# A change to a kernel

A Trainium2 kernel in Tile for eight cores. Each change is traced through the code before it is run; then its result is given, and at the end why.

## The inputs

From the reference program:

~~~python
kernel_name = 'mk_sandwich_d1_jaxref_r8_140a74'
~~~

The reference program's inputs, by name, type and shape, before any split over the cores:

~~~text
L0_attn_x: bfloat16 [2, 1024, 128]
L0_attn_wq: bfloat16 [128, 1024]
L0_attn_wk_down: bfloat16 [128, 64]
L0_attn_wv_down: bfloat16 [128, 64]
L0_attn_wk_up: bfloat16 [32, 128]
L0_attn_wv_up: bfloat16 [32, 128]
L0_attn_wo: bfloat16 [1024, 128]
L0_ffn_gate_weight: bfloat16 [32, 128]
L0_ffn_gate_bias: bfloat16 [32]
L0_ffn_w_gate: bfloat16 [32, 128, 64]
L0_ffn_w_up: bfloat16 [32, 128, 64]
L0_ffn_w_down: bfloat16 [32, 64, 128]
L0_ffn_shared_w_gate: bfloat16 [128, 64]
L0_ffn_shared_w_up: bfloat16 [128, 64]
L0_ffn_shared_w_down: bfloat16 [64, 128]
L0_ffn_anchor_w_gate: bfloat16 [16, 128, 32]
L0_ffn_anchor_w_up: bfloat16 [16, 128, 32]
L0_ffn_anchor_w_down: bfloat16 [16, 32, 128]
~~~

## The kernel

This version passes the check below. Parts that the changes do not touch are left out, as marked.

~~~python
from concourse import mybir
A = mybir.AluOpType
F = mybir.ActivationFunctionType
ENG = mybir.EngineType
BF = mybir.dt.bfloat16
F32 = mybir.dt.float32
I32 = mybir.dt.int32
U32 = mybir.dt.uint32
BIG = 3.0e38
LO, HI = 1.0e-25, 1.0e25
EPS = 1e-5
FILL = 0.6
SWITCH = 109
LNSET = "natural_log_exp_and_others"
SILUSET = "silu_and_others"
HOP = {"pe": 190, "act": 150, "dve": 150, "pool": 80, "dma": 0}
SAME = {"pe": 0, "act": 145, "dve": 128, "pool": 100, "dma": 0}
WINDOW = {"pe": 60, "act": 120, "dve": 120, "pool": 500, "dma": 0}
class Plan:
    def __init__(self):
        self.ops = []
        self.writer = {}
        self.readers = {}
        self.cfg = []
    def op(self, eng, cost, fn, r=(), w=(), after=0, boost=0, cfg="full"):
        i = len(self.ops)
        self.cfg.append(cfg)
        deps = set()
        for k in r:
            if k in self.writer:
                deps.add(self.writer[k])
        for k in w:
            if k in self.writer:
                deps.add(self.writer[k])
            deps.update(self.readers.get(k, ()))
        for k in r:
            self.readers.setdefault(k, []).append(i)
        for k in w:
            self.writer[k] = i
            self.readers[k] = []
        choices = eng if isinstance(eng, dict) else {eng: cost}
        self.ops.append((choices, fn, sorted(deps), after, boost))
    def schedule(self):
        n = len(self.ops)
        users = [[] for _ in range(n)]
        for i, o in enumerate(self.ops):
            for d in o[2]:
                users[d].append(i)
        prio = [0.0] * n
        for i in reversed(range(n)):
            e = min(self.ops[i][0], key=self.ops[i][0].get)
            prio[i] = self.ops[i][0][e] + self.ops[i][4] + max([prio[u] + HOP[e] for u in users[i]], default=0)
        free = {e: 0.0 for e in HOP}
        done = {}
        left = [len(o[2]) for o in self.ops]
        ready = [i for i in range(n) if not left[i]]
        order = []
        shape = "full"
        while ready:
            cand = []
            for i in ready:
                ch, fn, deps, after, _ = self.ops[i]
                best = None
                for e, c in ch.items():
                    if e == "pe" and self.cfg[i].split(">")[0] != shape:
                        c = c + SWITCH
                    t = max([free[e], after] + [done[d][1] + (SAME[e] if done[d][0] == e else HOP[done[d][0]]) for d in deps])
                    if best is None or t + c < best[0]:
                        best = (t + c, t, e)
                cand.append((best[1], best[0], best[2], i))
            t0, _, e0, _ = min(cand)
            same = [c for c in cand if c[2] == e0 and c[0] <= t0 + WINDOW[e0]]
            t, end, e, i = max(same, key=lambda c: (prio[c[3]], -c[3]))
            free[e] = end
            if e == "pe":
                shape = self.cfg[i].split(">")[-1]
            done[i] = (e, end, t)
            order.append((t, i, e))
            ready.remove(i)
            for u in users[i]:
                left[u] -= 1
                if not left[u]:
                    ready.append(u)
        order.sort()
        return order, done
def input_shard_spec():
    return {"L0_attn_x": ("core_a", None, None)}
def kernel(tc, ins, outs):
    nc = tc.nc
    out = outs[0]
    V, S, G, T = nc.vector, nc.scalar, nc.gpsimd, nc.tensor
    p = {k.replace("L0_attn_", "").replace("L0_ffn_", ""): v for k, v in ins.items()}
    with tc.sbuf_pool(name="c", bufs=1) as cp, tc.psum_pool(name="ps", bufs=1) as pp:
        made = {}
        def ct(shape, dt, name):
            if name not in made:
                made[name] = cp.tile(shape, dt, name=name)
            return made[name]
        nbank = [0]
        def bank(b, shape, dt, name):
            nbank[0] += 1
            return pp.tile(shape, dt, name=f"{name}{nbank[0]}", offset=2048 * b)
# ... lines 103 to 113 left out
        biasb = ct([128, 32], BF, "biasb")
# ... lines 115 to 130 left out
        for t, nm in ((gw, "gate"), (uw, "up")):
            nc.sync.dma_start(out=t[:, 0:2048].rearrange("f (e i) -> f e i", e=32), in_=p["w_" + nm].rearrange("e h i -> h e i"))
        for t, nm in ((gw, "gate"), (uw, "up")):
            nc.sync.dma_start(out=t[:, 2048:2560].rearrange("f (e i) -> f e i", e=16), in_=p["anchor_w_" + nm].rearrange("e h i -> h e i"))
# ... lines 135 to 137 left out
        nc.sync.dma_start(out=wd[0:64, 20, :], in_=p["shared_w_down"][:, :])
        def chunk_cols(w_, c):
            if c < 16:
                return w_[:, 0:2048].rearrange("f (q c) -> f q c", c=16)[:, :, c]
            if c < 20:
                return w_[:, 2048:2560].rearrange("f (q c) -> f q c", c=4)[:, :, c - 16]
            return w_[:, 2560:2624]
        P = Plan()
        op = P.op
        ident = ct([128, 128], BF, "ident")
        zt = ct([128, 128], BF, "zt")
        cen = ct([128, 128], BF, "cen")
        dio = ct([128, 32], F32, "dio")
        mhalf = ct([128, 1], F32, "mhalf")
        epst = ct([128, 1], F32, "epst")
        vv = [ct([128, 4, 2, 34], BF, f"vv{h}") for h in range(2)]
        pdiag = [ct([128, 8, 128], BF, f"pdiag{d}") for d in range(4)]
        gs = [ct([128, 8], F32, f"gs{t}") for t in range(2)]
        ones = ct([128, 1], F32, "ones")
        V.memset(ones[:], 1.0)
        V.memset(zt[:], 0.0)
        V.memset(ident[:], 0.0)
        V.memset(epst[:], EPS)
        V.memset(cen[:], -1.0 / 128)
        V.memset(mhalf[:], -0.5)
        for d in range(1, 4):
            V.memset(pdiag[d][:, :, 0:32 * d], 0.0)
        G.iota(dio[:], pattern=[[-4, 32]], base=0, channel_multiplier=1, allow_small_or_imprecise_dtypes=True)
        G.affine_select(out=ident[:], in_=ident[:], compare_op=A.not_equal, fill=1.0, base=0, pattern=[[-1, 128]], channel_multiplier=1)
        G.affine_select(out=cen[:], in_=cen[:], compare_op=A.not_equal, fill=127.0 / 128, base=0, pattern=[[-1, 128]], channel_multiplier=1)
        for h in range(2):
            G.memset(vv[h][:, :, :, 32:33], 1.0)
            G.memset(gs[h][:, 4:8], -BIG)
        def load(name, t):
            op("dma", 1, lambda: None, w=[name], after=t)
        load("pid", 3650)
        load("ident", 1650)
        load("cen", 1900)
        load("x0", 2870)
        load("wq0", 3250)
        load("wq1", 3650)
        load("wku", 3950)
        load("wkd", 4250)
        load("x1", 5050)
        load("wvd", 4850)
        load("wvu", 5000)
        load("wo", 6500)
        load("gwn", 6600)
        load("biasb", 6700)
        load("gw", 14000)
        load("uw", 15000)
# ... lines 189 to 195 left out
        op("dve", 70, lambda: V.tensor_copy(jf[:], ji[:]), ["ji"], ["jf"])
        op("dve", 146, lambda: V.tensor_scalar(sel[:], dio[:], jf[:], None, A.is_equal), ["jf"], ["sel"])
        op("dve", 146, lambda: V.tensor_scalar(cap[:], dio[:], jf[:], None, A.is_le), ["jf"], ["cap"])
        op("dve", 146, lambda: V.tensor_scalar(msk[:], dio[:], jf[:], -1.0e30, A.is_gt, A.mult), ["jf"], ["msk"])
        def evac(dst, src, cost_dve, cost_act, r, w, only=None):
            ch = {"dve": cost_dve, "act": cost_act}
            if only:
                ch = {only: ch[only]}
            box = []
            def fn(e):
                (V.tensor_copy if e == "dve" else S.copy)(dst(), src())
            fn.engine = True
            op(ch, 0, fn, r, w)
        tl = {}
        def alloc(key, b, shape, dt):
            tl[key] = bank(b, shape, dt, key)
            return tl[key]
# ... lines 213 to 219 left out
        gwT = ct([128, 32], BF, "gwT")
        def mm_wqT(a):
            ps = alloc(f"wqT{a}", a, [128, 2, 128], F32)
            for h in range(2):
                T.matmul(ps[:, h, :], lhsT=wq[a // 2][:, 2 * (a % 2) + h, :], rhs=cen[:], start=True, stop=True)
# ... lines 225 to 227 left out
        def turn(key, b, src, n):
            ps = alloc(key, b, [128, n], BF)
            T.transpose(ps[:], src[:], ident[0:n, 0:n])
        op("pe", 27, lambda: turn("upk", 7, wku, 32), ["wku", "ident"], ["b7"], cfg="r32")
        evac(lambda: upk[:], lambda: tl["upk"][:], 81, 100, ["b7"], ["upk"])
        def mm_cen(key, b, src):
            ps = alloc(key, b, [128, 64], F32)
            T.matmul(ps[:], lhsT=cen[:], rhs=src[:], start=True, stop=True)
        op("pe", 60, lambda: mm_cen("wkc", 4, wkd), ["wkd", "cen"], ["b4"])
        evac(lambda: wkc[:], lambda: tl["wkc"][:], 130, 120, ["b4"], ["wkc"])
        def mm_wqk():
            ps = alloc("wqk", 7, [128, 4, 2, 32], F32)
            for h in range(8):
                T.matmul(ps[:, h % 4, h // 4, :], lhsT=wqT[h // 2][:, h % 2, :], rhs=upk[:], start=True, stop=True)
# ... lines 242 to 256 left out
        def mm_xT(h, b):
            ps = alloc(f"xT{h}", b, [128, 512], BF)
            for k in range(4):
                T.transpose(ps[:, 128 * k:128 * k + 128], (x[0] if h == 0 else xh)[:, k, :], ident[:])
        def mm_qx(h, b):
            ps = alloc(f"qx{h}", b, [128, 128], F32)
            for k in range(4):
                T.matmul(ps[:, 32 * k:32 * k + 32], lhsT=x[h][:, k, :], rhs=selr[h][:, k, :], start=True, stop=True)
        def mm_ql(h, b):
            ps = alloc(f"ql{h}", b, [128, 4, 128], F32)
            for i in range(4):
                for k in range(2):
                    T.matmul(ps[64 * k:64 * k + 64, i, :], lhsT=wqk[:, i, :], rhs=qx[h][:], start=True, stop=True, tile_position=(0, 64 * k))
        def mm_kT(h, b):
            ps = alloc(f"kT{h}", b, [128, 256], F32)
            for k in range(2):
                T.matmul(ps[64 * k:64 * k + 64, :], lhsT=wkc[:], rhs=xT[h][:, 256 * k:256 * k + 256], start=True, stop=True, tile_position=(0, 64 * k))
        def mm_v(h, b):
            ps = alloc(f"v{h}", b, [128, 4, 64], F32)
            for k in range(4):
                T.matmul(ps[:, k, :], lhsT=xT[h][:, 128 * k:128 * k + 128], rhs=wvc[:], start=True, stop=True)
        def v_scale(h):
            V.tensor_tensor(vv[h][:, :, :, 0:32], tl[f"v{h}"][:].rearrange("p k (a l) -> p k a l", a=2), rstd[h][:].unsqueeze(2).unsqueeze(3).to_broadcast([128, 4, 2, 32]), A.mult)
        def mm_xr(h, b):
            ps = alloc(f"xr{h}", b, [128, 128], F32)
            for k in range(4):
                T.matmul(ps[32 * k:32 * k + 32, :], lhsT=sel[:], rhs=x[h][:, k, :], start=True, stop=True, tile_position=(0, 32 * k))
        def aggr(h):
            for k in range(4):
                V.bn_aggr(out=mv4[h][:, k, :], in_=st4[h][:, k, :])
        xh = ct([128, 4, 128], BF, "xh")
        def x_side(h, bx, bq, bl, bk, bv):
            def turn_x():
                op("pe", 430 if h == 0 else 264, lambda: mm_xT(h, bx), [f"x{h}" if h == 0 else "xh", "ident"], [f"b{bx}"])
                evac(lambda: xT[h][:], lambda: tl[f"xT{h}"][:], 331, 478, [f"b{bx}"], [f"xT{h}"], only="dve" if h else None)
            def norm_x(k):
                op("dve", 163, lambda: V.tensor_scalar(xh[:, k, :], x[1][:, k, :], rstd[1][:, k:k + 1], None, A.mult), ["x1", "rstd1"], [f"xh{k}", "xh"])
            if h == 0:
                turn_x()
            for k in range(4):
                op("dve", 202, lambda k=k: V.bn_stats(out=st4[h][:, k, :], in_=x[h][:, k, :]), [f"x{h}"], [f"st4{h}{k}"])
            op("dve", 300, lambda: aggr(h), [f"st4{h}{k}" for k in range(4)], [f"mv4{h}"])
            op("act", 190, lambda: S.activation(lnv[h][:], mv4[h][:, :, 1], F.Ln, bias=epst[:]), [f"mv4{h}", "TAB"], [f"lnv{h}"])
            op("act", 97, lambda: S.activation(rstd[h][:], lnv[h][:], F.Exp, scale=-0.5), [f"lnv{h}", "TAB"], [f"rstd{h}"])
            op("dve", 202, lambda: V.tensor_tensor(selr[h][:], sel[:].unsqueeze(1).to_broadcast([128, 4, 32]), rstd[h][:].unsqueeze(2).to_broadcast([128, 4, 32]), A.mult), ["sel", f"rstd{h}"], [f"selr{h}"])
            op("pe", 95, lambda: mm_qx(h, bq), [f"x{h}", f"selr{h}"], [f"b{bq}"])
            evac(lambda: qx[h][:], lambda: tl[f"qx{h}"][:], 198, 158, [f"b{bq}"], [f"qx{h}"])
            op("pe", 230, lambda: mm_ql(h, bl), ["wqk", f"qx{h}"], [f"b{bl}"], cfg="c64")
            evac(lambda: qlat[h][:], lambda: tl[f"ql{h}"][:], 598, 478, [f"b{bl}"], [f"qlat{h}"], only="dve" if h else None)
            if h == 1:
                for k in range(4):
                    norm_x(k)
                turn_x()
            op("pe", 220 if h == 0 else 140, lambda: mm_kT(h, bk), ["wkc", f"xT{h}"], [f"b{bk}"], cfg="c64")
            evac(lambda: kT[h][:], lambda: tl[f"kT{h}"][:], 331, 264, [f"b{bk}"], [f"kT{h}"], only="dve" if h else None)
        def v_side(h, bv):
            op("pe", 135, lambda: mm_v(h, bv), [f"xT{h}", "wvc"], [f"b{bv}"])
            if h == 0:
                op("dve", 335, lambda: v_scale(h), [f"b{bv}", f"rstd{h}"], ["vv00", "vv01"])
            else:
                op("dve", 331, lambda: V.tensor_copy(vv[1][:, :, :, 0:32], tl["v1"][:].rearrange("p k (a l) -> p k a l", a=2)), [f"b{bv}"], ["vv10", "vv11"])
        steps = [(0, k) for k in range(4)] + [(1, k) for k in range(8)]
        pr = {}
        for t, kb in steps:
            pr[t, kb] = pdiag[kb - 4 * t] if kb >= 4 * t else ct([128, 8, 128], BF, f"pr{t}{kb}")
        def PE_MASK(t, d):
            return t == 1 and d == 3
        def dims(t, kb):
            d = kb - 4 * t
            q0 = max(0, 32 * d)
            return d, q0, 128 - q0
        def score(t, kb, b):
            d, q0, w = dims(t, kb)
            ps = alloc(f"s{t}{kb}", b, [128, 2, 512], F32)
            sv = ps[:, :, 0:4 * w].rearrange("p a (h q) -> p a h q", h=4)
            for kv in range(2):
                r = 64 * (kb % 4 // 2) + 32 * kv
                r = slice(r, r + 32)
                c = 128 * (kb % 2)
                T.matmul(sv[:, kv, :, :], lhsT=kT[kb // 4][r, c:c + 128], rhs=qlat[t][r, :, q0:128], start=True, stop=not (d >= 0 and PE_MASK(t, d)), skip_group_check=d >= 0)
            if d >= 0 and PE_MASK(t, d):
                for kv in range(2):
                    T.matmul(sv[:, kv, :, 0:32], lhsT=ident[:], rhs=msk[:].unsqueeze(1).to_broadcast([128, 4, 32]), start=False, stop=True, skip_group_check=True)
        def expo(t, kb):
            d, q0, w = dims(t, kb)
            ps = tl[f"s{t}{kb}"]
            dst = pr[t, kb][:].rearrange("p (a h) q -> p a h q", a=2)
            sc = rstd[0][:, kb:kb + 1] if kb < 4 else 1.0
            if w == 128:
                S.activation(dst.rearrange("p a h q -> p a (h q)"), ps[:], F.Exp, scale=sc)
            else:
                S.activation(dst[:, :, :, q0:128], ps[:, :, 0:4 * w].rearrange("p a (h q) -> p a h q", a=2, h=4), F.Exp, scale=sc)
        def mask(t, kb, e):
            d, q0, w = dims(t, kb)
            p_ = pr[t, kb]
            (V if e == "dve" else G).tensor_tensor(p_[:, :, q0:q0 + 32], p_[:, :, q0:q0 + 32], cap[:].unsqueeze(1).to_broadcast([128, 8, 32]), A.mult)
        def mix(t, kb):
            if kb == 0:
                alloc(f"acc{t}", 4, [128, 8, 33], F32)
            for h in range(8):
                T.matmul(tl[f"acc{t}"][:, h, :], lhsT=pr[t, kb][:, h, :], rhs=vv[kb // 4][:, kb % 4, h // 4, 0:33],
                         start=kb == 0 and h == 0, stop=kb == 4 * t + 3, skip_group_check=True)
        def attend(i):
            t, kb = steps[i]
            d, q0, w = dims(t, kb)
            b = 2 * (i % 2)
            pm = d >= 0 and PE_MASK(t, d)
            prk = f"pd{d}" if d >= 0 else f"pr{t}{kb}"
            op("pe", 2.05 * w + (240 if pm else 0), lambda: score(t, kb, b), [f"kT{kb // 4}", f"qlat{t}"] + (["msk", "ident"] if pm else []), [f"b{b}", f"b{b + 1}"], cfg="row>full" if pm else "row")
            op("act", (144 if kb < 4 else 51) + 6.67 * w, lambda: expo(t, kb), [f"b{b}", f"b{b + 1}", "rstd0", "TAB"], [prk])
            if d >= 0 and not pm:
                def fn(e):
                    mask(t, kb, e)
                fn.engine = True
                op({"pool": 625, "dve": 202}, 0, fn, [prk, "cap"], [prk])
            op("pe", 205, lambda: mix(t, kb), [prk, f"vv{kb // 4}0", f"vv{kb // 4}1"] + (["b4"] if kb else []), ["b4"])
        def stats(t, nm, src, key, bankkey, act=False):
            s6 = ct([128, 6], F32, f"s6{nm}{t}")
            mv = ct([128, 2], F32, f"mv{nm}{t}")
            ve = ct([128, 1], F32, f"ve{nm}{t}")
            r = ct([128, 1], F32, f"r{nm}{t}")
            op("dve", 200, lambda: V.bn_stats(out=s6[:], in_=src()), [bankkey], [f"s6{nm}{t}"])
            op("dve", 75, lambda: V.bn_aggr(out=mv[:], in_=s6[:]), [f"s6{nm}{t}"], [f"mv{nm}{t}"])
            if act:
                op("act", 190, lambda: S.activation(ve[:], mv[:, 1:2], F.Ln, bias=epst[:]), [f"mv{nm}{t}", "TAB3"], [f"ve{nm}{t}"])
                op("act", 97, lambda: S.activation(r[:], ve[:], F.Exp, scale=-0.5), [f"ve{nm}{t}", "TAB3"], [f"r{nm}{t}"])
                return mv, r
            op("dve", 70, lambda: V.tensor_scalar(ve[:], mv[:, 1:2], EPS, None, A.add), [f"mv{nm}{t}"], [f"ve{nm}{t}"])
            op("pool", 505, lambda: G.tensor_tensor(r[:], ve[:], mhalf[:], A.pow), [f"ve{nm}{t}"], [f"r{nm}{t}"])
            return mv, r
        xnT = [ct([128, 128], BF, f"xnT{t}") for t in range(2)]
        x1c = [ct([128, 128], F32, f"x1c{t}") for t in range(2)]
        rec = ct([128, 2, 8], F32, "rec")
        def chain(t, guarded=False):
            yn = ct([128, 8, 32], BF, f"yn{t}")
            yT = ct([128, 2, 128], BF, f"yT{t}")
            x1 = ct([128, 128], F32, f"x1{t}")
            mr = ct([128, 1], F32, f"mr{t}")
            xn = ct([128, 128], BF, f"xn{t}")
            a = f"acc{t}"
            if not guarded:
                op("dve", 115, lambda: V.reciprocal(rec[:, t, :], tl[a][:, :, 32]), ["b4"], [f"rec{t}"])
                op("dve", 335, lambda: V.tensor_tensor(yn[:], tl[a][:, :, 0:32], rec[:, t, :].unsqueeze(2).to_broadcast([128, 8, 32]), A.mult), ["b4", f"rec{t}"], [f"yn{t}"])
            def mm_yT():
                ps = alloc(f"yT{t}", 7, [128, 2, 128], BF)
                for kv in range(2):
                    T.transpose(ps[:, kv, :], yn[:, 4 * kv:4 * kv + 4, :].rearrange("q h l -> q (h l)"), ident[:])
            op("pe", 130, mm_yT, [f"yn{t}"], ["b7"])
            evac(lambda: yT[:], lambda: tl[f"yT{t}"][:], 198, 260, ["b7"], [f"yT{t}"])
            def mm_at():
                ps = alloc(f"at{t}", 7, [128, 128], F32)
                for kv in range(2):
                    T.matmul(ps[:], lhsT=yT[:, kv, :], rhs=wvo[:, kv, :], start=kv == 0, stop=kv == 1)
            op("pe", 130, mm_at, [f"yT{t}", "wvo"], ["b7"])
            mv, r = stats(t, "a", lambda: tl[f"at{t}"][:], f"at{t}", "b7")
            cov, c2, va, vb, r2 = (ct([128, 1], F32, f"{s_}{t}") for s_ in ("cov", "c2", "va", "vb", "rb"))
            junk = ct([128, 128], F32, f"junk{t}")
            op("dve", 202, lambda: V.scalar_tensor_tensor(junk[:], tl[f"at{t}"][:], 2.0 / 128, xc[t][:], A.mult, A.mult, accum_out=cov[:]), ["b7", f"xc{t}"], [f"cov{t}"])
            op("dve", 130, lambda: V.scalar_tensor_tensor(va[:], mv[:, 1:2], r[:], cov[:], A.mult, A.add), [f"mva{t}", f"ra{t}", f"cov{t}"], [f"va{t}"])
            op("dve", 130, lambda: V.scalar_tensor_tensor(vb[:], va[:], r[:], xve[t][:], A.mult, A.add), [f"va{t}", f"ra{t}", f"xve{t}"], [f"vb{t}"])
            op("pool", 505, lambda: G.tensor_tensor(r2[:], vb[:], mhalf[:], A.pow), [f"vb{t}"], [f"rb{t}"])
            op("dve", 263, lambda: V.scalar_tensor_tensor(x1[:], tl[f"at{t}"][:], r[:], xc[t][:], A.mult, A.add), ["b7", f"ra{t}", f"xc{t}"], [f"x1{t}"])
            op("dve", 70, lambda: V.tensor_tensor(mr[:], mv[:, 0:1], r[:], A.mult), [f"mva{t}", f"ra{t}"], [f"mr{t}"])
            op("dve", 256, lambda: V.tensor_scalar(xn[:], x1[:], mr[:], r2[:], A.subtract, A.mult), [f"x1{t}", f"mr{t}", f"rb{t}"], [f"xn{t}"])
            op("dve", 70, lambda: V.tensor_tensor(c2[:], xmv[t][:, 0:1], mr[:], A.subtract), [f"mr{t}", f"xmv{t}"], [f"c2{t}"])
            op("pool", 574, lambda: G.tensor_scalar(x1c[t][:], x1[:], c2[:], None, A.add), [f"x1{t}", f"c2{t}"], [f"x1c{t}"])
            def mm_xn():
                ps = alloc(f"xnT{t}", 7, [128, 128], BF)
                T.transpose(ps[:], xn[:], ident[:])
            op("pe", 70, mm_xn, [f"xn{t}"], ["b7"])
            evac(lambda: xnT[t][:], lambda: tl[f"xnT{t}"][:], 131, 158, ["b7"], [f"xnT{t}"])
        cwb = [ct([128, 2, 128], BF, f"cwb{t}") for t in range(2)]
        def route(t, rb, between=None):
            rk = f"b{rb}"
            def n(s):
                return f"{s}{t}"
            th, s2, wsel, oh = (ct([128, 32], F32, n(s)) for s in ("th", "s2", "wsel", "oh"))
            sc = ct([128, 4, 8], F32, n("sc"))
            sc2 = ct([128, 4, 8], F32, n("sc2"))
            scf = sc[:].rearrange("p a b -> p (a b)")
            scg = sc2[:].rearrange("p a b -> p (a b)")
            top = ct([128, 4, 8], F32, n("top"))
            g8, t8 = ct([128, 8], F32, n("g8")), ct([128, 8], F32, n("t8"))
            pen = ct([128, 4], F32, n("pen"))
            wsum, wsc, rw = (ct([128, 1], F32, n(s)) for s in ("wsum", "wsc", "rw"))
            cw = ct([128, 32, 4], BF, n("cw"))
            cwa = ct([128, 16, 8], BF, n("cwa"))
            lgk = n("lg")
            def mm_lg():
                ps = alloc(lgk, rb, [128, 32], F32)
                T.matmul(ps[:], lhsT=xnT[t][:], rhs=gwT[:], start=True, stop=True)
            if t == 0:
                P.last_fill = mm_lg
            op("pe", 60, mm_lg, [n("xnT"), "gwT"], [rk])
            op("act", 78, lambda: S.activation(th[:], tl[lgk][:], F.Tanh, scale=0.5), [rk, "TAB2"], [n("th")])
            op("dve", 102, lambda: V.scalar_tensor_tensor(scf, th[:], 0.5, biasb[:], A.mult, A.add), [n("th"), "biasb"], [n("sc")])
            op("pool", 177, lambda: G.tensor_scalar(s2[:], th[:], 0.5, 0.5, A.mult, A.add), [n("th")], [n("s2")])
            def tops4():
                for g in range(4):
                    V.max(out=top[:, g, :], in_=sc[:, g, :])
            op("dve", 308, tops4, [n("sc")], [n("top")])
            op("dve", 73, lambda: V.tensor_tensor(gs[t][:, 0:4], top[:, :, 0], top[:, :, 1], A.add), [n("top")], [n("gs")])
            op("dve", 77, lambda: V.max(out=g8[:], in_=gs[t][:]), [n("gs")], [n("g8")])
            op("dve", 131, lambda: V.tensor_scalar(pen[:], gs[t][:, 0:4], g8[:, 1:2], -BIG, A.is_lt, A.mult), [n("g8")], [n("pen")])
            op("dve", 102, lambda: V.tensor_tensor(sc2[:], sc[:], pen[:].unsqueeze(2).to_broadcast([128, 4, 8]), A.add), [n("pen"), n("sc")], [n("sc2")])
            op("dve", 102, lambda: V.max(out=t8[:], in_=scg), [n("sc2")], [n("t8")])
            op("dve", 163, lambda: V.scalar_tensor_tensor(wsel[:], scg, t8[:, 5:6], s2[:], A.is_ge, A.mult, accum_out=wsum[:]), [n("t8"), n("sc2"), n("s2")], [n("wsel"), n("wsum")])
            op("dve", 146, lambda: V.tensor_scalar(oh[:], scg, t8[:, 0:1], 0.1, A.is_ge, A.mult), [n("t8"), n("sc2")], [n("oh")])
            op("dve", 70, lambda: V.tensor_scalar(wsc[:], wsum[:], 1e-20, 5.0, A.add, A.mult), [n("wsum")], [n("wsc")])
            op("dve", 75, lambda: V.reciprocal(rw[:], wsc[:]), [n("wsc")], [n("rw")])
            ohp = oh[:].rearrange("p (l two) -> p l two", two=2)
            op("pool", 400, lambda: G.tensor_tensor(cwa[:], ohp[:, :, 0:1].to_broadcast([128, 16, 8]), ohp[:, :, 1:2].to_broadcast([128, 16, 8]), A.add), [n("oh")], [n("cwa")])
            op("dve", 240, lambda: V.tensor_scalar(cw[:], wsel[:].unsqueeze(2).to_broadcast([128, 32, 4]), rw[:], None, A.mult), [n("wsel"), n("rw")], [n("cw")])
            def mm_cb():
                ps = alloc(n("cb"), rb, [128, 2, 128], F32)
                T.matmul(ps[:, 0, :], lhsT=cw[:].rearrange("t e r -> t (e r)"), rhs=ident[:], start=True, stop=True)
                T.matmul(ps[:, 1, :], lhsT=cwa[:].rearrange("t e r -> t (e r)"), rhs=ident[:], start=True, stop=True)
            if between:
                between()
            op("pe", 132, mm_cb, [n("cw"), n("cwa")], [rk])
            evac(lambda: cwb[t][:], lambda: tl[n("cb")][:], 331, 264, [rk], [n("cwb")])
        def size(g):
            return (128, 4, 512) if g < 5 else (64, 1, 128)
        sg = {(t, g): ct([128, 512], BF, f"sg{t}{g}") for t in range(2) for g in range(6)}
        npair = [0]
        PAIRS = ((0, 1), (2, 3), (4, 5))
        def hidden(t, g, cast=False, cw_eng=("dve", "pool")):
            m, n, N = size(g)
            bg, bu = PAIRS[npair[0] % 3]
            npair[0] += 1
            a = sg[t, g][0:m, 0:N]
            key = f"sg{t}{g}"
            def mm(nm, b, w_):
                ps = alloc(f"{nm}{t}{g}", b, [128, 512], F32)
                for c in range(n):
                    T.matmul(ps[0:m, 128 * c:128 * c + 128], lhsT=chunk_cols(w_, 4 * g + c), rhs=xnT[t][:], start=True, stop=True)
            op("pe", 66 * n, lambda: mm("g", bg, gw), [f"xnT{t}", "gw"], [f"b{bg}"])
            op("pe", 66 * n, lambda: mm("u", bu, uw), [f"xnT{t}", "uw"], [f"b{bu}"])
            op("act", 40 + 0.86 * N, lambda: S.activation(a, tl[f"g{t}{g}"][0:m, 0:N], F.Silu), [f"b{bg}", "TAB2"], [key])
            if cast:
                u_ = ct([128, 512], BF, f"uc{t}{g}")
                op("act", 40 + 0.86 * N, lambda: S.copy(u_[0:m, 0:N], tl[f"u{t}{g}"][0:m, 0:N]), [f"b{bu}"], [f"uc{t}{g}"])
                def mul(e):
                    (V if e == "dve" else G).tensor_tensor(a, a, u_[0:m, 0:N], A.mult)
                mul.engine = True
                op({"dve": 0.52 * N + 70, "pool": 2.16 * N}, 0, mul, [key, f"uc{t}{g}"], [key])
            else:
                op("dve", 1.05 * N + 65, lambda: V.tensor_tensor(a, a, tl[f"u{t}{g}"][0:m, 0:N], A.mult), [key, f"b{bu}"], [key])
        def weigh(t, g, eng=None):
            key = f"sg{t}{g}"
            ch = {"dve": 335, "pool": 1107}
            if eng:
                ch = {eng: ch[eng]}
            def fn(e):
                a3 = sg[t, g][:].rearrange("p (c t) -> p c t", c=4)
                (V if e == "dve" else G).tensor_tensor(a3, a3, cwb[t][:, g // 4, :].unsqueeze(1).to_broadcast([128, 4, 128]), A.mult)
            fn.engine = True
            op(ch, 0, fn, [key, f"cwb{t}"], [key])
        def down(t, g, first, last, b):
            m, n, N = size(g)
            def fn():
                if first:
                    alloc(f"o{t}", b, [128, 128], F32)
                for c in range(n):
                    T.matmul(tl[f"o{t}"][:], lhsT=sg[t, g][0:m, 128 * c:128 * c + 128], rhs=wd[0:m, 4 * g + c, :],
                             start=first and c == 0, stop=last and c == n - 1)
            op("pe", 66 * n, fn, [f"sg{t}{g}", "wd"] + ([] if first else [f"b{b}"]), [f"b{b}"])
        res = [ct([128, 128], BF, f"res{t}") for t in range(2)]
        def fin(t, b, act):
            oc = ct([128, 128], F32, f"oc{t}")
            mv3, r3 = stats(t, "c", lambda: tl[f"o{t}"][:], f"o{t}", f"b{b}", act=act)
            op("dve", 256, lambda: V.tensor_scalar(oc[:], tl[f"o{t}"][:], mv3[:, 0:1], None, A.subtract), [f"b{b}", f"mvc{t}"], [f"oc{t}"])
            op("dve", 263, lambda: V.scalar_tensor_tensor(res[t][:], oc[:], r3[:], x1c[t][:], A.mult, A.add), [f"oc{t}", f"rc{t}", f"x1c{t}"], [f"res{t}"])
        x_side(0, 5, 4, 3, 2, 5)
        op("pe", 33, lambda: mm_cen("wvc", 4, wvd), ["wvd", "cen"], ["b4"])
        evac(lambda: wvc[:], lambda: tl["wvc"][:], 130, 120, ["b4"], ["wvc"])
        v_side(0, 5)
        attend(0)
        attend(1)
# ... lines 536 to 539 left out
        def residual(h):
            op("pe", 70, lambda: mm_xr(h, 5), ["sel", f"x{h}"], ["b5"], cfg="col")
            op("dve", 200, lambda: V.bn_stats(out=xs6[h][:], in_=tl[f"xr{h}"][:]), ["b5"], [f"xs6{h}"])
            op("dve", 75, lambda: V.bn_aggr(out=xmv[h][:], in_=xs6[h][:]), [f"xs6{h}"], [f"xmv{h}"])
            op("dve", 258, lambda: V.tensor_scalar(xc[h][:], tl[f"xr{h}"][:], xmv[h][:, 0:1], None, A.subtract), ["b5", f"xmv{h}"], [f"xc{h}"])
            op("dve", 70, lambda: V.tensor_scalar(xve[h][:], xmv[h][:, 1:2], EPS, None, A.add), [f"xmv{h}"], [f"xve{h}"])
        residual(0)
        op("pe", 16, lambda: turn("upv", 7, wvu, 32), ["wvu", "ident"], ["b7"], cfg="r32")
        evac(lambda: upv[:], lambda: tl["upv"][:], 81, 100, ["b7"], ["upv"], only="dve")
        def mm_wvo():
            ps = alloc("wvo", 5, [128, 2, 128], F32)
            for h in range(4):
                T.matmul(ps[32 * h:32 * h + 32, :, :], lhsT=upv[:], rhs=wo[:, h::4, :], start=True, stop=True, tile_position=(0, 32 * h))
        op("pe", 160, mm_wvo, ["upv", "wo"], ["b5"], cfg="col")
        evac(lambda: wvo[:], lambda: tl["wvo"][:], 331, 264, ["b5"], ["wvo"], only="dve")
        op("pe", 16, lambda: turn("gwT", 5, gwn, 32), ["gwn", "ident"], ["b5"], cfg="r32")
        evac(lambda: gwT[:], lambda: tl["gwT"][:], 81, 100, ["b5"], ["gwT"], only="dve")
        residual(1)
        chain(0)
        for i in range(4, 12):
            attend(i)
        op("act", 1283, lambda: S.preload_act_table_set(SILUSET), [], ["TAB", "TAB2"])
        chain(1)
        recc = ct([128, 2, 8], F32, "recc")
        okj = ct([128, 2, 8], F32, "okj")
        okc = ct([128, 1], F32, "okc")
        oki = ct([1, 1], I32, "oki")
        def mm_ok():
            ps = alloc("ok", 6, [1, 1], F32)
            T.matmul(ps[:], lhsT=okc[:], rhs=ones[:], start=True, stop=True)
        def count_ok():
            op("pool", 177, lambda: G.tensor_scalar(recc[:], rec[:], LO, HI, A.max, A.min), ["rec0", "rec1"], ["recc"])
            op("dve", 102, lambda: V.scalar_tensor_tensor(okj[:], recc[:], 1.0, rec[:], A.mult, A.is_equal, accum_out=okc[:]), ["recc", "rec0", "rec1"], ["okc"])
            op("pe", 60, mm_ok, ["okc"], ["b6"])
            op("dve", 70, lambda: V.tensor_copy(oki[:], tl["ok"][:]), ["b6"], ["oki"])
        route(0, 6, count_ok)
        CAST0 = (1, 4)
        CAST1 = (0, 1, 2, 3)
        for g in range(6):
            hidden(0, g, g in CAST0)
        for g in range(5):
            weigh(0, g)
        route(1, 7)
        for g in range(6):
            hidden(1, g, g in CAST1)
        for i, g in enumerate((5, 0, 1, 2, 3, 4)):
            down(0, g, i == 0, i == 5, 6)
        fin(0, 6, False)
        for g in range(5):
            weigh(1, g)
        for i, g in enumerate((5, 0, 1, 2, 3, 4)):
            down(1, g, i == 0, i == 5, 7)
        op("act", 1283, lambda: S.preload_act_table_set(LNSET), [], ["TAB2", "TAB3"])
        fin(1, 7, True)
        order, done = P.schedule()
        with tc.manual_schedule(engines={ENG.PE, ENG.Activation, ENG.DVE, ENG.Pool}):
            warm = bank(6, [128, 128], F32, "warm")
            def fill(n):
                for _ in range(n):
                    T.matmul(warm[:], lhsT=zt[:], rhs=zt[:], start=True, stop=True)
            fill(22)
            pe = [o for o in order if o[2] == "pe"]
            gap = {pe[k][1]: pe[k + 1][0] - done[pe[k][1]][1] for k in range(len(pe) - 1)}
            filling = True
            for t_, i, e in order:
                fn = P.ops[i][1]
                filling = filling and fn is not P.last_fill
                fn(e) if getattr(fn, "engine", False) else fn()
                if filling and gap.get(i, 0) > 150:
                    fill(int((gap[i] - 60) * (0.9 if t_ < 8000 else FILL) / 60))
        def guarded_attention(t):
            K = 512 * (t + 1)
# ... lines 612 to 617 left out
            yn = ct([128, 8, 32], BF, f"yn{t}")
            G.iota(past[:, 0:K], pattern=[[1, K]], base=-512 * t, channel_multiplier=-4, allow_small_or_imprecise_dtypes=True)
            V.tensor_scalar(past[:, 0:K], past[:, 0:K], jf[:], -1.0e30, A.is_gt, A.mult)
            for h in range(8):
                kv, i = h // 4, h % 4
                for c in range(2 * t + 2):
                    r = 64 * (c % 2) + 32 * kv
                    ps = bank(c, [128, 256], F32, "gs")
                    T.matmul(ps[:], lhsT=qlat[t][r:r + 32, i, :], rhs=(kTn if c < 2 else kT[1])[r:r + 32, :], start=True, stop=True)
                    V.tensor_tensor(sm[:, 256 * c:256 * c + 256], ps[:], past[:, 256 * c:256 * c + 256], A.add)
# ... lines 628 to 631 left out
                for kb in range(4 * t + 4):
                    T.transpose(pst[:, 128 * kb:128 * kb + 128], pq[:, 128 * kb:128 * kb + 128], ident[:])
                V.tensor_copy(pT[:, 0:K], pst[:, 0:K])
                pa = bank(4, [128, 33], F32, "ga")
                for kb in range(4 * t + 4):
                    T.matmul(pa[:], lhsT=pT[:, 128 * kb:128 * kb + 128], rhs=vv[kb // 4][:, kb % 4, kv, 0:33], start=kb == 0, stop=kb == 4 * t + 3)
                V.reciprocal(rl[:], pa[:, 32:33])
                V.tensor_scalar(yn[:, h, :], pa[:, 0:32], rl[:], None, A.mult)
        engines = [ENG.PE, ENG.Activation, ENG.DVE, ENG.Pool]
        good = nc.values_load(oki[0:1, 0:1], engines=engines, min_val=0, max_val=2048)
        with tc.If(good < 2048):
# ... lines 643 to 645 left out
            for k in range(4):
                V.tensor_scalar(xf[:, k, :], x[0][:, k, :], rstd[0][:, k:k + 1], None, A.mult)
            ps = bank(0, [128, 512], BF, "gx")
            for k in range(4):
                T.transpose(ps[:, 128 * k:128 * k + 128], xf[:, k, :], ident[:])
            V.tensor_copy(xT[0][:], ps[:])
            mm_kT(0, 1)
            V.tensor_copy(kTn[:], tl["kT0"][:])
            guarded_attention(0)
            guarded_attention(1)
            S.preload_act_table_set(SILUSET)
            P = Plan()
            op = P.op
            for t in range(2):
                chain(t, True)
                route(t, 6 + t)
                for g in range(6):
                    hidden(t, g)
                for g in range(5):
                    weigh(t, g, "dve")
                for g in range(6):
                    down(t, g, g == 0, g == 5, 6 + t)
                fin(t, 6 + t, False)
            for ch, fn, _, _, _ in P.ops:
                fn("dve" if "dve" in ch else "act") if getattr(fn, "engine", False) else fn()
        every = [ct([128, 8, 128], BF, f"every{t}") for t in range(2)]
        outv = out.rearrange("b (t p j) f -> t p b j f", t=2, p=128, j=4)
        with tc.collective(replica_groups=[list(range(8))], shared_outs=[every[0][:], every[1][:]], sems=2) as cc:
# ... lines 674 to 678 left out
~~~

## The check

Each version is built for the chip and then run in the instruction-level simulator with its race detector on. The run must end, and the outputs must be finite and agree with the reference within bounds. A version can fail by a data race, a semaphore race, a deadlock, NaN or inf, wrong values, a read of memory that it has not written, or a refusal by the build. The simulator fills memory that was never written with NaN and refuses most reads of bytes that still belong to an earlier tile. Tile gives a tile its slot at its first write; tiles of one tag take their slots in the order in which the code first writes them, while other ready work may be reordered; a deadlock over slots is found when the kernel is built.

## Change 1, to the kernel above

~~~diff
--- before.py
+++ after.py
@@ -7,6 +7,7 @@
 I32 = mybir.dt.int32
 U32 = mybir.dt.uint32
 BIG = 3.0e38
+NT = 1
 LO, HI = 1.0e-25, 1.0e25
 EPS = 1e-5
 FILL = 0.6
@@ -152,7 +153,7 @@
         epst = ct([128, 1], F32, "epst")
         vv = [ct([128, 4, 2, 34], BF, f"vv{h}") for h in range(2)]
         pdiag = [ct([128, 8, 128], BF, f"pdiag{d}") for d in range(4)]
-        gs = [ct([128, 8], F32, f"gs{t}") for t in range(2)]
+        gs = [ct([128, 2, 8], F32, f"gs{t}") for t in range(2)]
         ones = ct([128, 1], F32, "ones")
         V.memset(ones[:], 1.0)
         V.memset(zt[:], 0.0)
@@ -167,9 +168,22 @@
         G.affine_select(out=cen[:], in_=cen[:], compare_op=A.not_equal, fill=127.0 / 128, base=0, pattern=[[-1, 128]], channel_multiplier=1)
         for h in range(2):
             G.memset(vv[h][:, :, :, 32:33], 1.0)
-            G.memset(gs[h][:, 4:8], -BIG)
+            G.memset(gs[h][:, :, 4:8], -BIG)
+        spread = [[ct([128, 128], BF, f"spread{k}{a}") for a in range(2)] for k in range(NT)]
+        part = ct([128, 128], BF, "part")
+        def band(t, first, width, value):
+            G.memset(t[:], value)
+            G.affine_select(out=t[:], in_=t[:], compare_op=A.is_ge, fill=0.0, base=width * first, pattern=[[1, 128]], channel_multiplier=-width)
+            G.affine_select(out=t[:], in_=t[:], compare_op=A.is_ge, fill=0.0, base=width - 1 - width * first, pattern=[[-1, 128]], channel_multiplier=width)
+        for k in range(NT):
+            band(spread[k][0], 64 * k, 4, 1.0)
+            band(spread[k][1], 64 * k + 32, 8, 0.1)
+            band(part, 64 * k + 48, 8, 0.1)
+            G.tensor_tensor(spread[k][1][:], spread[k][1][:], part[:], A.add)
         def load(name, t):
             op("dma", 1, lambda: None, w=[name], after=t)
+        for t in range(2):
+            V.memset(ct([128, 2, 64], BF, f"cwm{t}")[:], 0.0)
         load("pid", 3650)
         load("ident", 1650)
         load("cen", 1900)
@@ -315,6 +329,11 @@
                 op("dve", 335, lambda: v_scale(h), [f"b{bv}", f"rstd{h}"], ["vv00", "vv01"])
             else:
                 op("dve", 331, lambda: V.tensor_copy(vv[1][:, :, :, 0:32], tl["v1"][:].rearrange("p k (a l) -> p k a l", a=2)), [f"b{bv}"], ["vv10", "vv11"])
+        warm = bank(6, [128, 128], F32, "warm")
+        def fill(n):
+            for _ in range(n):
+                T.matmul(warm[:], lhsT=zt[:], rhs=zt[:], start=True, stop=True)
+        FILLS = (2, 2, 1, 1, 3, 3, 3, 3, 3, 2, 1, 0)
         steps = [(0, k) for k in range(4)] + [(1, k) for k in range(8)]
         pr = {}
         for t, kb in steps:
@@ -369,7 +388,10 @@
                     mask(t, kb, e)
                 fn.engine = True
                 op({"pool": 625, "dve": 202}, 0, fn, [prk, "cap"], [prk])
-            op("pe", 205, lambda: mix(t, kb), [prk, f"vv{kb // 4}0", f"vv{kb // 4}1"] + (["b4"] if kb else []), ["b4"])
+            op("pe", 205, lambda: mix(t, kb), [prk, f"vv{kb // 4}0", f"vv{kb // 4}1", f"fl{i - 2}"] + (["b4"] if kb else []), ["b4", f"mix{i}"])
+            n = FILLS[i]
+            if n:
+                op("pe", 66 * n, lambda: fill(n), [f"mix{i}"], [f"fl{i}"])
         def stats(t, nm, src, key, bankkey, act=False):
             s6 = ct([128, 6], F32, f"s6{nm}{t}")
             mv = ct([128, 2], F32, f"mv{nm}{t}")
@@ -426,55 +448,73 @@
             op("pe", 70, mm_xn, [f"xn{t}"], ["b7"])
             evac(lambda: xnT[t][:], lambda: tl[f"xnT{t}"][:], 131, 158, ["b7"], [f"xnT{t}"])
         cwb = [ct([128, 2, 128], BF, f"cwb{t}") for t in range(2)]
-        def route(t, rb, between=None):
+        def route(ts, rb, between=None):
             rk = f"b{rb}"
+            m = len(ts)
+            t0 = "".join(map(str, ts))
             def n(s):
-                return f"{s}{t}"
-            th, s2, wsel, oh = (ct([128, 32], F32, n(s)) for s in ("th", "s2", "wsel", "oh"))
-            sc = ct([128, 4, 8], F32, n("sc"))
-            sc2 = ct([128, 4, 8], F32, n("sc2"))
-            scf = sc[:].rearrange("p a b -> p (a b)")
-            scg = sc2[:].rearrange("p a b -> p (a b)")
-            top = ct([128, 4, 8], F32, n("top"))
-            g8, t8 = ct([128, 8], F32, n("g8")), ct([128, 8], F32, n("t8"))
-            pen = ct([128, 4], F32, n("pen"))
-            wsum, wsc, rw = (ct([128, 1], F32, n(s)) for s in ("wsum", "wsc", "rw"))
-            cw = ct([128, 32, 4], BF, n("cw"))
-            cwa = ct([128, 16, 8], BF, n("cwa"))
+                return f"{s}{t0}"
+            th, s2, sc, sc2, wsel = (ct([128, m, 32], F32, n(s)) for s in ("th", "s2", "sc", "sc2", "wsel"))
+            top = ct([128, m, 4, 8], F32, n("top"))
+            g8, t8 = ct([128, m, 8], F32, n("g8")), ct([128, m, 8], F32, n("t8"))
+            lt = ct([128, m, 4], F32, n("lt"))
+            wsum, wsc, rw = (ct([128, m], F32, n(s)) for s in ("wsum", "wsc", "rw"))
+            cwT = ct([128, 128], BF, n("cwT"))
+            cwm = ct([128, 2, 64], BF, n("cwm"))
             lgk = n("lg")
             def mm_lg():
-                ps = alloc(lgk, rb, [128, 32], F32)
-                T.matmul(ps[:], lhsT=xnT[t][:], rhs=gwT[:], start=True, stop=True)
-            if t == 0:
-                P.last_fill = mm_lg
-            op("pe", 60, mm_lg, [n("xnT"), "gwT"], [rk])
-            op("act", 78, lambda: S.activation(th[:], tl[lgk][:], F.Tanh, scale=0.5), [rk, "TAB2"], [n("th")])
-            op("dve", 102, lambda: V.scalar_tensor_tensor(scf, th[:], 0.5, biasb[:], A.mult, A.add), [n("th"), "biasb"], [n("sc")])
-            op("pool", 177, lambda: G.tensor_scalar(s2[:], th[:], 0.5, 0.5, A.mult, A.add), [n("th")], [n("s2")])
-            def tops4():
-                for g in range(4):
-                    V.max(out=top[:, g, :], in_=sc[:, g, :])
-            op("dve", 308, tops4, [n("sc")], [n("top")])
-            op("dve", 73, lambda: V.tensor_tensor(gs[t][:, 0:4], top[:, :, 0], top[:, :, 1], A.add), [n("top")], [n("gs")])
-            op("dve", 77, lambda: V.max(out=g8[:], in_=gs[t][:]), [n("gs")], [n("g8")])
-            op("dve", 131, lambda: V.tensor_scalar(pen[:], gs[t][:, 0:4], g8[:, 1:2], -BIG, A.is_lt, A.mult), [n("g8")], [n("pen")])
-            op("dve", 102, lambda: V.tensor_tensor(sc2[:], sc[:], pen[:].unsqueeze(2).to_broadcast([128, 4, 8]), A.add), [n("pen"), n("sc")], [n("sc2")])
-            op("dve", 102, lambda: V.max(out=t8[:], in_=scg), [n("sc2")], [n("t8")])
-            op("dve", 163, lambda: V.scalar_tensor_tensor(wsel[:], scg, t8[:, 5:6], s2[:], A.is_ge, A.mult, accum_out=wsum[:]), [n("t8"), n("sc2"), n("s2")], [n("wsel"), n("wsum")])
-            op("dve", 146, lambda: V.tensor_scalar(oh[:], scg, t8[:, 0:1], 0.1, A.is_ge, A.mult), [n("t8"), n("sc2")], [n("oh")])
+                ps = alloc(lgk, rb, [128, m, 32], F32)
+                for k, t in enumerate(ts):
+                    T.matmul(ps[:, k, :], lhsT=xnT[t][:], rhs=gwT[:], start=True, stop=True)
+            def mm_T():
+                ps = alloc(n("cT"), rb, [128, 128], BF)
+                T.transpose(ps[:], cwm[:].rearrange("p a b -> p (a b)"), ident[:])
+            def mm_cb():
+                ps = alloc(n("cb"), rb, [128, m, 2, 128], F32)
+                for k in range(m):
+                    for a in range(2):
+                        T.matmul(ps[:, k, a, :], lhsT=spread[k][a][:], rhs=cwT[:], start=True, stop=True)
+            def bias():
+                return biasb[:].unsqueeze(1).to_broadcast([128, m, 32])
+            def per_token(ap, w_):
+                return ap.to_broadcast([128, m, w_])
+            def tops():
+                for k in range(m):
+                    for g in range(4):
+                        V.max(out=top[:, k, g, :], in_=sc[:, k, 8 * g:8 * g + 8])
+            def max_g8():
+                for k in range(m):
+                    V.max(out=g8[:, k, :], in_=gs[ts[0]][:, k, :])
+            def max_t8():
+                for k in range(m):
+                    V.max(out=t8[:, k, :], in_=sc2[:, k, :])
+            def weights():
+                for k in range(m):
+                    V.scalar_tensor_tensor(wsel[:, k, :], sc2[:, k, :], t8[:, k, 5:6], s2[:, k, :], A.is_ge, A.mult, accum_out=wsum[:, k:k + 1])
+            gst = gs[ts[0]]
+            w1 = 70 + 32 * m
+            op("pe", 25 + 25 * m, mm_lg, [f"xnT{t}" for t in ts] + ["gwT"], [rk])
+            op("act", 50 + 27 * m, lambda: S.activation(th[:], tl[lgk][:], F.Tanh, scale=0.5), [rk, "TAB2"], [n("th")])
+            op("dve", w1, lambda: V.scalar_tensor_tensor(sc[:], th[:], 0.5, bias(), A.mult, A.add), [n("th"), "biasb"], [n("sc")])
+            op("pool", 100 + 77 * m, lambda: G.tensor_scalar(s2[:], th[:], 0.5, 0.5, A.mult, A.add), [n("th")], [n("s2")])
+            op("dve", 308 * m, tops, [n("sc")], [n("top")])
+            op("dve", 68 + 4 * m, lambda: V.tensor_tensor(gst[:, 0:m, 0:4], top[:, :, :, 0], top[:, :, :, 1], A.add), [n("top")], [n("gs")])
+            op("dve", 77 * m, max_g8, [n("gs")], [n("g8")])
+            op("dve", 68 + 4 * m, lambda: V.tensor_tensor(lt[:], gst[:, 0:m, 0:4], per_token(g8[:, :, 1:2], 4), A.is_lt), [n("g8")], [n("lt")])
+            op("dve", w1, lambda: V.scalar_tensor_tensor(sc2[:].rearrange("p m (g e) -> p (m g) e", g=4), lt[:].rearrange("p m g -> p (m g)").unsqueeze(2).to_broadcast([128, 4 * m, 8]), -BIG, sc[:].rearrange("p m (g e) -> p (m g) e", g=4), A.mult, A.add), [n("lt"), n("sc")], [n("sc2")])
+            op("dve", 102 * m, max_t8, [n("sc2")], [n("t8")])
+            op("dve", 163 * m, weights, [n("t8"), n("sc2"), n("s2")], [n("wsel"), n("wsum")])
+            op("dve", w1, lambda: V.tensor_tensor(cwm[:, 0:m, 32:64].rearrange("p m (w l) -> p m l w", w=2), sc2[:].rearrange("p m (l w) -> p m l w", w=2), t8[:, :, 0:1].unsqueeze(3).to_broadcast([128, m, 16, 2]), A.is_ge), [n("t8"), n("sc2")], [n("cwm1")])
             op("dve", 70, lambda: V.tensor_scalar(wsc[:], wsum[:], 1e-20, 5.0, A.add, A.mult), [n("wsum")], [n("wsc")])
             op("dve", 75, lambda: V.reciprocal(rw[:], wsc[:]), [n("wsc")], [n("rw")])
-            ohp = oh[:].rearrange("p (l two) -> p l two", two=2)
-            op("pool", 400, lambda: G.tensor_tensor(cwa[:], ohp[:, :, 0:1].to_broadcast([128, 16, 8]), ohp[:, :, 1:2].to_broadcast([128, 16, 8]), A.add), [n("oh")], [n("cwa")])
-            op("dve", 240, lambda: V.tensor_scalar(cw[:], wsel[:].unsqueeze(2).to_broadcast([128, 32, 4]), rw[:], None, A.mult), [n("wsel"), n("rw")], [n("cw")])
-            def mm_cb():
-                ps = alloc(n("cb"), rb, [128, 2, 128], F32)
-                T.matmul(ps[:, 0, :], lhsT=cw[:].rearrange("t e r -> t (e r)"), rhs=ident[:], start=True, stop=True)
-                T.matmul(ps[:, 1, :], lhsT=cwa[:].rearrange("t e r -> t (e r)"), rhs=ident[:], start=True, stop=True)
+            op("dve", w1, lambda: V.tensor_tensor(cwm[:, 0:m, 0:32], wsel[:], per_token(rw[:].unsqueeze(2), 32), A.mult), [n("wsel"), n("rw")], [n("cwm0")])
             if between:
                 between()
-            op("pe", 132, mm_cb, [n("cw"), n("cwa")], [rk])
-            evac(lambda: cwb[t][:], lambda: tl[n("cb")][:], 331, 264, [rk], [n("cwb")])
+            op("pe", 70, mm_T, [n("cwm0"), n("cwm1")], [rk])
+            evac(lambda: cwT[:], lambda: tl[n("cT")][:], 131, 158, [rk], [n("cwT")])
+            op("pe", 132 * m, mm_cb, [n("cwT")], [rk])
+            for k, t in enumerate(ts):
+                evac(lambda t=t: cwb[t][:], lambda k=k: tl[n("cb")][:, k, :, :], 331, 264, [rk], [f"cwb{t}"])
         def size(g):
             return (128, 4, 512) if g < 5 else (64, 1, 128)
         sg = {(t, g): ct([128, 512], BF, f"sg{t}{g}") for t in range(2) for g in range(6)}
@@ -520,6 +560,8 @@
                 for c in range(n):
                     T.matmul(tl[f"o{t}"][:], lhsT=sg[t, g][0:m, 128 * c:128 * c + 128], rhs=wd[0:m, 4 * g + c, :],
                              start=first and c == 0, stop=last and c == n - 1)
+            if t == 0 and first:
+                P.last_fill = fn
             op("pe", 66 * n, fn, [f"sg{t}{g}", "wd"] + ([] if first else [f"b{b}"]), [f"b{b}"])
         res = [ct([128, 128], BF, f"res{t}") for t in range(2)]
         def fin(t, b, act):
@@ -572,14 +614,14 @@
             op("dve", 102, lambda: V.scalar_tensor_tensor(okj[:], recc[:], 1.0, rec[:], A.mult, A.is_equal, accum_out=okc[:]), ["recc", "rec0", "rec1"], ["okc"])
             op("pe", 60, mm_ok, ["okc"], ["b6"])
             op("dve", 70, lambda: V.tensor_copy(oki[:], tl["ok"][:]), ["b6"], ["oki"])
-        route(0, 6, count_ok)
+        route((0,), 6, count_ok)
         CAST0 = (1, 4)
         CAST1 = (0, 1, 2, 3)
         for g in range(6):
             hidden(0, g, g in CAST0)
         for g in range(5):
             weigh(0, g)
-        route(1, 7)
+        route((1,), 7)
         for g in range(6):
             hidden(1, g, g in CAST1)
         for i, g in enumerate((5, 0, 1, 2, 3, 4)):
@@ -593,10 +635,6 @@
         fin(1, 7, True)
         order, done = P.schedule()
         with tc.manual_schedule(engines={ENG.PE, ENG.Activation, ENG.DVE, ENG.Pool}):
-            warm = bank(6, [128, 128], F32, "warm")
-            def fill(n):
-                for _ in range(n):
-                    T.matmul(warm[:], lhsT=zt[:], rhs=zt[:], start=True, stop=True)
             fill(22)
             pe = [o for o in order if o[2] == "pe"]
             gap = {pe[k][1]: pe[k + 1][0] - done[pe[k][1]][1] for k in range(len(pe) - 1)}
@@ -658,7 +696,7 @@
             op = P.op
             for t in range(2):
                 chain(t, True)
-                route(t, 6 + t)
+                route((t,), 6 + t)
                 for g in range(6):
                     hidden(t, g)
                 for g in range(5):
~~~

### Trace

1. The diff in order.
- `NT = 1` is added.
- `gs[t]` grows to [128, 2, 8], and its memset covers `[:, :, 4:8]`.
- `spread[0][0..1]` and `part` are built on Pool.
- `cwm0` and `cwm1` [128, 2, 64] are zeroed on VectorE.
- `warm` (bank 6) and `fill` move up, out of the scheduled block.
- `FILLS` is added. `attend` gains fill ops with keys `fl{i}` and `mix{i}`.
- `route` takes a tuple, drops `oh`/`cw`/`cwa`, and makes three PSUM tiles in its bank: `lg`, `cT`, `cb`.
- `P.last_fill` moves from `mm_lg` to the first `down` of t = 0.
- The calls become `route((0,), 6, …)`, `route((1,), 7)` and `route((t,), 6 + t)`.

2. Is `spread` the right selector? `band(spread[0][0], 0, 4, 1.0)` keeps a column c when c - 4p >= 0 and 3 - c + 4p >= 0. Row 0 keeps columns 0..3, row 15 keeps 60..63, row 31 keeps 124..127, and rows 32 and up keep none. `band(spread[0][1], 32, 8, 0.1)` has base 256, so row 32 keeps 0..7 and row 47 keeps 120..127. `part` does the same for rows 48..63. Their sum repeats each of the 16 pairs over 8 columns, as `cwa` did. All are bf16 SBUF operands on Pool, so no PSUM is touched there.

3. Does `cwm` line up with those rows? The second half of the row is written as `"p m (w l) -> p m l w"`, so column 32 + 16w + l holds expert 2l + w. After the transpose, row 32 + l is w = 0 and row 48 + l is w = 1, which match `spread` and `part`. Columns 0..31 hold the weights. Columns 64..127 hold the memset zeros under the same name, `cwm{t}`, so no unwritten NaN enters the product. `cT` is [128, 128] bf16, the input's dtype as a transpose requires, and `cb` is 1 × 2 × 128 fp32 = 1024 B, inside one 2 KiB bank.

4. Is the grouped masking the same? `lt` is 1 where a group is below the second maximum, and `lt * -BIG + sc` equals the old penalty plus score. With m = 1, `top` is [128, 1, 4, 8], and the sum fills `gst[:, 0:1, 0:4]`. Columns 4:8 hold -BIG from the memset. `max_g8` reads `gs[t][:, 0, :]`, all eight columns written. `weights` passes `t8[:, 0, 5:6]`, a [128, 1] scalar. The broadcasts come to [128, 1, 16, 2] and [128, 4, 8] on both sides. Nothing wrong shows here.

5. Do the new keys order the fills against attention? `mix{i}` is written by the mix, `fl{i}` by the fill, and mix i reads `fl{i - 2}`. For i = 0 and 1 the key has no writer and is skipped. The middle trip i = 6 gives 3 matmuls after mix 6. The last, i = 11, has `FILLS` 0 and gives none. `n` is local to each `attend` call, so the closure is correct. The op carries no `"b6"`, though it writes `warm`, which is in bank 6.

6. Who else owns bank 6 while `warm` is in use? `mm_lg` of t = 0 allocates `lg0` there, with dependencies `["xnT0", "gwT"]` and write key `b6`. Since no fill names `b6`, the planner sees no relation over bank 6 between `lg0` and the fills. Before the change, `P.last_fill = mm_lg` ended all filling exactly when this tile was first written, so the lifetimes of `warm` and `lg0` were disjoint.

7. When is `mm_lg` of t = 0 planned? It needs `xnT0`, the end of `chain(0)`, and `gwT`. Adding the listed costs and hops after mix 3 gives roughly 4.5 to 6 µs, with two Pool pow steps of 505 among them. The eight steps of t = 1 each carry an Exp of up to 144 + 6.67 × 128 ≈ 998, so they last about 7 µs or more. PE waits on ScalarE between steps, so `mm_lg` fits into a hole once ready. Fills for i = 8, 9 and 10 (3, 2, 1 matmuls) are then likely to be emitted after it. Its reader, `Tanh`, needs `TAB2`, whose writer follows every Exp because it also writes `TAB`, so `lg0` must stay live across those fills.

8. If `mm_lg` came later than all attention fills, would the clash go away? The replay loop still calls `fill(...)` after any PE op with a gap over 150 while `filling` is true, now up to `down(0, 5)`. In that span bank 6 holds `lg0`, `ok`, `cT0` and `cb0`. The `hidden` steps cost PE about 528, against about 480 per Silu plus casts on ScalarE and about 600 on VectorE, over three bank pairs. Gaps there, or during the 1283 table load, are to be expected.

9. What does the machine do with that interleaving? `warm` takes bank 6 at `fill(22)`. `lg0` covers the same bytes, so its first write must wait for `warm` to be released, and a release depends on every accessor of `warm`. Later accessors are fills placed behind `mm_lg` in the fixed order of the same TensorE stream. `tc.manual_schedule` lists `ENG.PE`, so TensorE issues its instructions in the order written and the later fills cannot pass `mm_lg`. `mm_lg` waits for the release, and the release waits for fills behind `mm_lg`, which is a cycle.

10. Could it be wrong values instead? If overlapping offsets did not hold a tile back, the fill's `start=True` zeros would replace all of `lg0` before `Tanh`, giving wrong router weights or a read refused as another tile's bytes. That is second to the cycle, which comes up at slot assignment.

11. Remaining places: the guarded path makes a new `Plan`, so setting `last_fill` there has no effect on the replay. Net SBUF growth is well under 2 KiB.

12. Weighing: the router rewrite holds. The extended life of `warm` over bank 6's later tiles is the fault. It is met on nearly any planned order, since both attention fills and gap fills now reach past `mm_lg`. The forecast is a deadlock over the slot, found at build, with wrong values as the next possibility.

Verdict before the run: it deadlocks (chance of passing: 14 in 100).

### Result

The version deadlocked.

~~~text
concourse.bass_interp.DeadlockException: Deadlock detected!
Tile lg045_765 (needed by I-766, InstMatmult from kernel.py::468) is waiting for a slot of tag 'offset=12288 bytes=2048 bufs=1 align_bytes=32' of pool 'ps' (bufs=1); all of that tag's slots are held by warm1_232.
If the tiles on a line above must be live at the same time, raise bufs= for their tag or give some of them another tag.
If tiles on the same bytes must be live at the same time, give one of them other bytes, for example with offset= or a larger ring window.
Core 0, ins I-769, InstMatmult from kernel.py::532 deadlocked waiting for instruction I-766, InstMatmult from kernel.py::468 to start in instruction I-769
Core 0, ins I-770, InstMatmult from kernel.py::532 deadlocked waiting for instruction I-769, InstMatmult from kernel.py::532 to start in instruction I-770
Core 0, ins I-771, InstMatmult from kernel.py::532 deadlocked waiting for instruction I-770, InstMatmult from kernel.py::532 to start in instruction I-771
Core 0, ins I-774, InstActivation from kernel.py::497 deadlocked waiting for instruction I-766, InstMatmult from kernel.py::468 to complete in instruction I-774
Core 0, ins I-777, InstMatmult from kernel.py::431 deadlocked waiting for instruction I-772, InstMatmult from kernel.py::532 to start in instruction I-777
Core 0, ins I-778, InstMatmult from kernel.py::431 deadlocked waiting for instruction I-777, InstMatmult from kernels/tile
~~~

## Trying a fix

Steps 6, 8 and 9 found it: `lg045_765` (I-766, line 468) waits for bank 6, offset 12288, held by `warm1_232`, whose later fills follow I-766 on TensorE. The repair must keep bank 6 for `warm` until `down(0, 5)`, where `P.last_fill` now stands, and key the fills.

~~~diff
--- before.py
+++ after.py
@@ -392,5 +392,5 @@
             n = FILLS[i]
             if n:
-                op("pe", 66 * n, lambda: fill(n), [f"mix{i}"], [f"fl{i}"])
+                op("pe", 66 * n, lambda: fill(n), [f"mix{i}"], [f"fl{i}", "b6"])
         def stats(t, nm, src, key, bankkey, act=False):
             s6 = ct([128, 6], F32, f"s6{nm}{t}")
@@ -608,12 +608,12 @@
         oki = ct([1, 1], I32, "oki")
         def mm_ok():
-            ps = alloc("ok", 6, [1, 1], F32)
+            ps = alloc("ok", 7, [1, 1], F32)
             T.matmul(ps[:], lhsT=okc[:], rhs=ones[:], start=True, stop=True)
         def count_ok():
             op("pool", 177, lambda: G.tensor_scalar(recc[:], rec[:], LO, HI, A.max, A.min), ["rec0", "rec1"], ["recc"])
             op("dve", 102, lambda: V.scalar_tensor_tensor(okj[:], recc[:], 1.0, rec[:], A.mult, A.is_equal, accum_out=okc[:]), ["recc", "rec0", "rec1"], ["okc"])
-            op("pe", 60, mm_ok, ["okc"], ["b6"])
-            op("dve", 70, lambda: V.tensor_copy(oki[:], tl["ok"][:]), ["b6"], ["oki"])
-        route((0,), 6, count_ok)
+            op("pe", 60, mm_ok, ["okc"], ["b7"])
+            op("dve", 70, lambda: V.tensor_copy(oki[:], tl["ok"][:]), ["b7"], ["oki"])
+        route((0,), 7, count_ok)
         CAST0 = (1, 4)
         CAST1 = (0, 1, 2, 3)
~~~

`lg0`, `ok`, `cT0` and `cb0` move to bank 7, where the `b7` key puts them after `chain(1)` and before `lg1`. The next tile in bank 6 is `o0`; gap fills stop there, and the `b6` key puts every attention fill before it. No space is added. The risks are a left-out user of bank 6 and a value fault that the deadlock hid; both look small. Chance of passing: 87 in 100.

The patched version passed the check.

The pass bears out the cause; the patched version was not run on a chip. It cures the fault and keeps the longer filling. It gives up overlap of `route((0,), …)` with `chain(1)` and with the next router on bank 7. "The repair must keep bank 6 for `warm`" is too strong: ending all fills at `mm_lg`, the attention fills included, would also separate the tiles. The new `b6` key on fills was not tested alone.

## Why change 1 failed

A placed tile's first write waits for the last use of the earlier tiles on its bytes, so in a `tc.manual_schedule` region an earlier tile must have no use left behind that write on the same listed engine. Tile's hold on the bytes until the earlier tile's last use and TensorE's written order, which `tc.manual_schedule` fixes here, give this rule. Before the change `if t == 0: P.last_fill = mm_lg` kept it: filling stopped before `lg0` was written.

On a chip. The build stops while the instructions are being ordered, so no program exists and nothing reaches a chip.

The trace in hindsight. The forecast was right. Step 9 decided it, resting on steps 6 and 8.

Step 7 is false in "Fills for i = 8, 9 and 10 (3, 2, 1 matmuls) are then likely to be emitted after it". On TensorE the message puts only the four-matmul chunk loop of `hidden`, from I-769, between I-766 and I-777, which is `mm_at` of t = 1. That `mm_at` needs mix 11, and mix 11 and mix 10 read `fl9` and `fl8`. So fills 8 and 9 came before `lg0`; fill 10 is unsettled. `mm_lg` itself came after mix 11, so it took no hole between the steps, as step 7 had expected. Its "about 7 µs or more" is not refuted: the eight Exp costs sum to about 6.3 µs, and the first score, the last mix and their hops add to that.

Step 12 leans on the same point in "both attention fills and gap fills now reach past `mm_lg`": of the attention fills, only fill 10 could have done so. Step 8's gap fills are likely to carry the case. The result settles step 10's doubt: the overlap held the tile back.

To carry over. When the marker that ends filler matmuls moves later, list every tile first written on the filler's bank before the new end, and check whether one filler tile spans them.
